# Hybrid linear and windowed attention block followed by a mixture-of-experts layer

A Trainium2 kernel in raw Bass, and a series of changes to it. Each change is traced through the code, then its result is given.

The kernel handles four sequences of 512 tokens with 128 features, cut into 16 tiles of 128 tokens, four (`TB`) to a sequence. The sync queue loads inputs, sends the bf16 parts of q and k out to `qk_scratch` and back as stacks, streams the expert weights and stores the output. The tensor engine transposes and multiplies into the eight banks of `ps`, the scalar engine evaluates activations and copies banks out, the vector engine does statistics, maxima, residues and sums, and gpsimd builds constants and masks. Each engine runs its own instruction stream, and handovers go through named semaphores that a producer raises and a consumer awaits at a count computed from the loop indices. Many buffers have two slots, indexed modulo 2, and a slot is rewritten after a wait that counts its last reader.

## The inputs

The reference program's inputs, by name, type and shape:

~~~text
L0_attn_x: float32 [4, 512, 128]
L0_attn_wq_lin: float32 [128, 128]
L0_attn_bq_lin: float32 [128]
L0_attn_wk_lin: float32 [128, 128]
L0_attn_bk_lin: float32 [128]
L0_attn_wv_lin: float32 [128, 128]
L0_attn_bv_lin: float32 [128]
L0_attn_wq_loc: float32 [128, 128]
L0_attn_bq_loc: float32 [128]
L0_attn_wk_loc: float32 [128, 128]
L0_attn_bk_loc: float32 [128]
L0_attn_wv_loc: float32 [128, 128]
L0_attn_bv_loc: float32 [128]
L0_attn_wo: float32 [128, 128]
L0_attn_bo: float32 [128]
L0_attn_wg1: float32 [384, 128]
L0_attn_bg1: float32 [128]
L0_attn_wg2: float32 [128, 128]
L0_attn_bg2: float32 [128]
L0_attn_rel_bias: float32 [129, 16]
L0_attn_ln_g: float32 [128]
L0_attn_ln_b: float32 [128]
L0_ffn_ln_g: float32 [128]
L0_ffn_ln_b: float32 [128]
L0_ffn_abel_w: float32 [128, 128]
L0_ffn_abel_b: float32 [128]
L0_ffn_gate_w_moe: float32 [128, 8]
L0_ffn_gate_b_moe: float32 [8]
L0_ffn_w1: float32 [8, 128, 512]
L0_ffn_b1: float32 [8, 512]
L0_ffn_w2: float32 [8, 512, 128]
L0_ffn_b2: float32 [8, 128]
L0_ffn_gens: float32 [3, 128, 128]
L0_ffn_mix_w: float32 [256, 1]
L0_ffn_mix_b: float32 [1]
~~~

## The kernel

This version passes the check below. Parts that the changes do not touch are left out, as marked.

~~~python
import concourse.bass as bass
from concourse import mybir
from contextlib import ExitStack
def attention_and_moe_block(nc, x, vecs, rows, w_loc, w_more, rel_t, b1_cols, b2, w1, w2,
                            qk_scratch, out):
    f32, f32r, bf16, f16 = mybir.dt.float32, mybir.dt.float32r, mybir.dt.bfloat16, mybir.dt.float16
    ALU, ACT, AX = mybir.AluOpType, mybir.ActivationFunctionType, mybir.AxisListType
    P = 128
    NB, S, D = x.shape
    TB = S // P
    NT = NB * TB
    TOK = NB * S
    E, _, DF = w1.shape
    NC = DF // P
    NHEAD, HD = 16, 8
    NPAIR = NHEAD // 2
    HALF = 32
    BQ = 64
    NBLK = S // BQ
    SP = S + 2 * HALF
    QK = S + SP
    SPLITS = 3
    QTERM = [0, 0, 0, 1, 1, 2]
    KTERM = [0, 1, 2, 0, 1, 0]
    NTERM = len(QTERM)
    VG = HD + 1
    VW = SPLITS * 2 * VG
    NEG = -1e30
    EPS = 1e-5
    SCALE = float(HD) ** -0.5
    P_SHIFT = 12 * 0.6931471805599453
    EXPM_SQUARINGS, EXPM_DEGREE = 4, 8
    NG = 3
    (V_BQLIN, V_BQLOC, V_BKLOC, V_BV0, V_BV1, V_BG1, V_BG2, V_G, V_B, V_FG, V_FB, V_ABEL,
     V_MIX1, V_MIX2, V_MIXB, V_GATEB) = range(16)
    (M_QLIN, M_KLIN, M_VLIN, M_WO, M_G1LIN, M_G1WIN, M_G1H, M_WG2, M_ABEL, M_GEN) = range(10)
    M_GATE = (M_GEN + NG) * P
    ctx = ExitStack()
    with ctx:
        def sb(name, shape, dt, c=ctx):
            return c.enter_context(nc.sbuf_tensor(name, shape, dt))
        def sem(name):
            return ctx.enter_context(nc.semaphore(name))
        xs = sb("xs", [P, NT, P], f32)
        hA = sb("hA", [P, NB, SP], f32)
        hF = sb("hF", [P, TOK], f32)
        lin_t = sb("lin_t", [P, TOK], f32)
        win_t = sb("win_t", [P, TOK], f32)
        vec = sb("vec", [P, 16], f32)
        wloc = sb("wloc", [P, 3 * P], f32)
        wm = sb("wm", [P, M_GATE + E], f32)
        rowb = sb("rowb", [P, 3, P], f32)
        row1 = sb("row1", [1, 3 * P], f32)
        ident = sb("ident", [P, P], f32)
        identh = sb("identh", [P, P], bf16)
        id64 = sb("id64", [P, 4, BQ], bf16)
        ones1 = sb("ones1", [1, P], f32)
        sel24 = sb("sel24", [SPLITS * 8, 8, P], bf16)
# ... lines 59 to 67 left out
        def sw(name, shape, dt):
            return sb(name, shape, dt, win_ctx)
# ... lines 70 to 113 left out
        def sg(name, shape, dt):
            return sb(name, shape, dt, gate_ctx)
# ... lines 116 to 150 left out
        ps = ctx.enter_context(nc.psum_tensor("ps", [P, 8, 512], f32))
        names = """vecs_in wloc_in wmore_in rows_in rel_in b1_in
            consts_made ones_made rows_ps rowb_made dve_step act_step sqrt_done z_ready z_used zT_done hA_done hF_done
            pads_set stacks_set qk_ps qk32_done part1_done res1_done part2_done part3_done
            v_ps v1_done vres_done v2_done v3_done vaug_set
            lin_in_ps lin_q_made lin_kmin lin_exp lin_tiles_made kv_ps kv_made num_ps lin_nat_made lin_t_ps lin_t_made
            logit_ps logit_copied logitT_ps logit_made wds_made wdT_ps wdT_made
            band_masked thi_done tmid_done tables_made mv_set sel_made
            s_ps max_taken negmax_split negmaxT_ps negmaxT_done rel_turned
            st_ps p_done p1_done p2_done pv_ps pv_taken o_normed oT_ps oT_done
            gh_ps gh_done gate_ps gate_done mixed proj_ps proj_added
            abel_ps abel_done abn_ps abn_done base_made acc_ps acc_made
            w_split h_ps hid_done hidh_done hidl_done wb_ps wb_copied y_ps y_scaled y_added
            ex_ps ex_done non_ps dif_done gl_done gs_done yo_done imix_made expm_seed bank_free b1s small_made q_spread""".split()
        s = {n: sem(n) for n in names}
        x_in = [sem(f"x_in{b}") for b in range(NB)]
        scratch_out = [sem(f"scratch_out{b}") for b in range(NB)]
        stacks_in = [sem(f"stacks_in{i}") for i in range(2)]
        out_written = [sem(f"out_written{k}") for k in range(2)]
        w_in = [sem(f"w_in{i}") for i in range(2)]
        vcol = lambda i: vec[:, i:i + 1]
        wmat = lambda i: wm[:, i * P:(i + 1) * P]
        LN_GROUPS = [(0, TB), (TB, NT)]
        NU = E * NB
        block = ctx.enter_context(nc.Block())
        @block.sync
        def _(sp):
            for b in range(NB):
                sp.dma_start(xs[:, b * TB:(b + 1) * TB, :], x[b].rearrange("(t p) d -> p t d", p=P)).then_inc(x_in[b], 16)
                if b == 0:
                    sp.dma_start(vec[:, :], vecs).then_inc(s["vecs_in"], 16)
                    sp.dma_start(wloc[:, :], w_loc).then_inc(s["wloc_in"], 16)
            sp.dma_start(wm[:, :], w_more).then_inc(s["wmore_in"], 16)
            sp.dma_start(b1c[:, :], b1_cols).then_inc(s["b1_in"], 16)
            sp.dma_start(b2s[:, :], b2).then_inc(s["b1_in"], 16)
            sp.wait_ge(s["stacks_set"], 3)
            def parts_out(b):
                sp.wait_ge(s["part3_done"], b + 1)
                sp.dma_start(qk_scratch[b], qks[:, b % 2, :, :]).then_inc(scratch_out[b], 16)
            def stacks_back(b):
                sp.wait_ge(scratch_out[b], 16)
                if b >= 1:
                    sp.wait_ge(s["q_spread"], 2 * b)
                if b >= 2:
                    sp.wait_ge(s["st_ps"], 2 * NPAIR * (b - 1))
                for half in range(2):
                    for t in range(NTERM):
                        r0 = half * 64 + 8 * t
                        rows_of = qk_scratch[b][half * 64:(half + 1) * 64]
                        q_src = rows_of[:, QTERM[t], 0:S].rearrange("(p d) n -> d p n", d=HD)
                        k_src = rows_of[:, KTERM[t], S:QK].rearrange("(p d) n -> d p n", d=HD)
                        sp.dma_start(qin[r0:r0 + HD, :, :], q_src).then_inc(stacks_in[b % 2], 16)
                        sp.dma_start(kst[r0:r0 + HD, b % 2, :, :], k_src).then_inc(stacks_in[b % 2], 16)
            parts_out(0)
            stacks_back(0)
            for b in range(1, NB):
                parts_out(b)
            for b in range(1, NB):
                stacks_back(b)
            sp.wait_ge(s["oT_done"], 2 * NB)
            sp.wait_ge(s["p2_done"], 8 * NB)
            sp.wait_ge(s["pv_ps"], 8 * NB)
            for e in range(E):
                if e >= 2:
                    sp.wait_ge(s["w_split"], 4 * (e - 1))
                sp.dma_start(w1r[:, e % 2, :], w1[e]).then_inc(w_in[e % 2], 16)
                sp.dma_start(w2r[:, e % 2, :, :], w2[e].rearrange("(c p) d -> p c d", p=P)).then_inc(w_in[e % 2], 16)
            for i in range(NT // 2):
                sp.wait_ge(s["yo_done"], i + 1)
                b, t = divmod(2 * i, TB)
                sp.dma_start(out[b, t * P:(t + 2) * P, :].rearrange("(t p) d -> p t d", p=P),
                             yo[:, i % 2, :, :]).then_inc(out_written[i % 2], 16)
            for k in range(2):
                sp.wait_ge(out_written[k], 16 * (NT // 4))
        @block.gpsimd
        def _(pool):
            nc.gpsimd.memset(ident[:, :], 0.0).then_inc(s["consts_made"], 1)
            nc.gpsimd.memset(hA[:, :, 0:HALF], 0.0).then_inc(s["pads_set"], 1)
            nc.gpsimd.memset(hA[:, :, HALF + S:SP], 0.0).then_inc(s["pads_set"], 1)
            pool.wait_ge(s["consts_made"], 1)
            nc.gpsimd.affine_select(out=ident[:, :], in_=ident[:, :], compare_op=ALU.not_equal, fill=1.0,
                                    base=0, pattern=[[-1, P]], channel_multiplier=1).then_inc(s["consts_made"], 1)
            pool.dma_start(row1[:, :], rows).then_inc(s["rows_in"], 16)
            for half in range(2):
                src = bass.AP(tensor=rel_t.tensor, offset=0, ap=[[1, BQ], [rel_t.shape[1], NHEAD], [1, P]])
                pool.dma_start(tbr[half * 64:half * 64 + 64, :, :], src).then_inc(s["rel_in"], 16)
            nc.gpsimd.memset(sel24[:, :, :], 0.0).then_inc(s["sel_made"], 1)
            for k in range(SPLITS):
                pool.wait_ge(s["sel_made"], k + 1)
                nc.gpsimd.affine_select(out=sel24[:, :, :], in_=sel24[:, :, :], compare_op=ALU.not_equal, fill=1.0,
                                        base=-8 * k, pattern=[[-1, 8], [0, P]],
                                        channel_multiplier=1).then_inc(s["sel_made"], 1)
            pool.wait_ge(s["rel_turned"], 1)
            for half in range(2):
                t = tb[half * 64:half * 64 + 64, :, :]
                nc.gpsimd.affine_select(out=t, in_=t, compare_op=ALU.is_ge, fill=NEG, base=0,
                                        pattern=[[0, NHEAD], [1, P]], channel_multiplier=-1).then_inc(s["band_masked"], 1)
            for half in range(2):
                t = tb[half * 64:half * 64 + 64, :, :]
                pool.wait_ge(s["band_masked"], 2)
                nc.gpsimd.affine_select(out=t, in_=t, compare_op=ALU.is_ge, fill=NEG, base=2 * HALF,
                                        pattern=[[0, NHEAD], [-1, P]], channel_multiplier=1).then_inc(s["band_masked"], 1)
        @block.tensor
        def _(te):
# ... lines 255 to 318 left out
            for b in range(NB):
                if b >= 1:
                    te.wait_ge(s["logit_copied"], b)
                mm(ps[0:E, 3, :], wm[:, M_GATE:M_GATE + E], hF[:, b * S:(b + 1) * S],
                   start=True, stop=True).then_inc(s["logit_ps"], 1)
            te.wait_ge(s["logit_copied"], NB)
            for t in range(NT):
                last = nc.tensor.transpose(ps[:, 3, t * E:(t + 1) * E], lgT[:, t * P:(t + 1) * P], ident[0:E, 0:E])
            last.then_inc(s["logitT_ps"], 1)
            def scores_for_max(b):
                te.wait_ge(stacks_in[b % 2], 16 * 2 * 2 * NTERM * (b // 2 + 1))
                for p in range(NPAIR):
                    for g in range(2):
                        n = (b * NPAIR + p) * 2 + g
                        if n >= 2:
                            te.wait_ge(s["max_taken"], n - 1)
                        te.wait_ge(s["q_spread"], 2 * (b + 1))
                        mm(ps[:, g, :], identh[:, :], bs[:, p:p + 1, :].broadcast_to((P, 4, P)), start=True, stop=False)
                        for i in range(4):
                            k0 = (4 * g + i) * BQ
                            last = mm(ps[:, g, i * P:(i + 1) * P], qst[:, b % 2, p, 4 * g + i, :],
                                      kst[:, b % 2, p, k0:k0 + P], start=False, stop=(i == 3))
                        last.then_inc(s["s_ps"], 1)
            def negmax_rows(b):
                te.wait_ge(s["negmax_split"], b + 1)
                if b >= 1:
                    te.wait_ge(s["pv_taken"], NPAIR * b)
                tv = ps[:, 6, :].bitcast(bf16).rearrange("p (i c) -> p i c", c=P)
                for i in range(NBLK):
                    last = nc.tensor.transpose(tv[0:24, i, :], nms[:, i, :, :].rearrange("p a c -> p (a c)"), identh[:, :])
                last.then_inc(s["negmaxT_ps"], 1)
            def probabilities_and_values(b):
                for p in range(NPAIR):
                    n = b * NPAIR + p
                    k = 2 + 2 * (n % 2)
                    if n >= 2:
# ... lines 355 to 369 left out
                                      start=False, stop=(i == 3))
                        last.then_inc(s["st_ps"], 1)
                    if p >= 1:
                        values(b, p - 1)
                values(b, NPAIR - 1)
            def values(b, p):
                n = b * NPAIR + p
                if n >= 2:
                    te.wait_ge(s["pv_taken"], n - 1)
                if b >= 1 and p == 0:
                    te.wait_ge(s["oT_done"], 2 * b)
                te.wait_ge(s["p2_done"], n + 1)
                if p == 0:
                    te.wait_ge(s["v3_done"], 2 * (b + 1))
                    if b == 0:
                        te.wait_ge(s["vaug_set"], 1)
                for i in range(NBLK):
                    o = ps[:, 6 + p % 2, i * VW:(i + 1) * VW]
                    c = slice(i * P, (i + 1) * P)
                    mm(o, p1[:, n % 2, c], vaug[:, b, i, p, :], start=True, stop=False)
                    last = mm(o, p2[:, n % 2, c], vaug[:, b, i, p, :], start=False, stop=True)
                last.then_inc(s["pv_ps"], 1)
            def outputs_transposed(b):
                te.wait_ge(s["o_normed"], b + 1)
                if b + 1 < NB:
                    te.wait_ge(s["negmaxT_done"], b + 2)
                for j in range(2):
                    for i in range(4):
                        last = nc.tensor.transpose(ps[0:64, 6 + j, i * P:(i + 1) * P], on[:, b % 2, 4 * j + i, :], ident[:, :])
                    last.then_inc(s["oT_ps"], 1)
# ... lines 400 to 415 left out
            for b in range(NB):
# ... lines 417 to 422 left out
                last.then_inc(s["wdT_ps"], 1)
            te.wait_ge(s["oT_done"], 2 * NB)
            def gate_hidden(b):
                if b >= 2:
                    te.wait_ge(s["gh_done"], b - 1)
                c = slice(b * S, (b + 1) * S)
                o = ps[:, 2 + b % 2, :]
                mm(o, wmat(M_G1H), hA[:, b, HALF:HALF + S], start=True, stop=False)
                mm(o, wmat(M_G1LIN), lin_t[:, c], start=False, stop=False)
                mm(o, wmat(M_G1WIN), win_t[:, c], start=False, stop=True).then_inc(s["gh_ps"], 1)
            te.wait_ge(s["p1_done"], 8 * NB)
            gate_hidden(0)
            for b in range(NB):
                if b + 1 < NB:
                    gate_hidden(b + 1)
                te.wait_ge(s["gh_done"], b + 1)
                if b >= 2:
                    te.wait_ge(s["gate_done"], b - 1)
                mm(ps[:, 4 + b % 2, :], wmat(M_WG2), gh[:, b % 2, :], start=True, stop=True).then_inc(s["gate_ps"], 1)
            def project(b):
                te.wait_ge(s["mixed"], b + 1)
                if b >= 2:
                    te.wait_ge(s["proj_added"], b - 1)
                for t in range(TB):
                    last = mm(ps[:, 6 + b % 2, t * P:(t + 1) * P], go[:, b % 2, t * P:(t + 1) * P], wmat(M_WO), start=True, stop=True)
                last.then_inc(s["proj_ps"], 1)
            for b in range(NB):
                project(b)
            te.wait_ge(s["gh_done"], NB)
            te.wait_ge(s["gate_done"], NB)
            te.wait_ge(s["wdT_made"], 2 * NB)
            te.wait_ge(s["b1_in"], 32)
            te.wait_ge(s["imix_made"], 1)
            for b in range(NB):
                if b >= 2:
# ... lines 458 to 534 left out
            n_ex = 0
            te.wait_ge(s["expm_seed"], 1)
            for u in range(NU + 1):
                if u < NU:
# ... lines 539 to 541 left out
                if n_ex >= 1:
                    te.wait_ge(s["ex_done"], n_ex)
                step = next(steps, None)
                if step is not None:
                    step.then_inc(s["ex_ps"], 1)
                    n_ex += 1
            assert next(steps, None) is None
            te.wait_ge(s["ex_done"], n_ex)
            for i in range(NT // 2):
                te.wait_ge(s["y_added"], NU - NB + (2 * i) // TB + 1)
                if i >= 2:
                    te.wait_ge(s["yo_done"], i - 1)
                for j in range(2):
                    t = 2 * i + j
                    last = mm(ps[:, 0 + i % 2, j * (P + 1):(j + 1) * (P + 1)], acc[:, t * P:(t + 1) * P], rr[:, :],
                              start=True, stop=True)
                last.then_inc(s["non_ps"], 1)
        @block.scalar
        def _(act):
            A = nc.scalar.activation
            steps = [0]
            def link(ins):
                steps[0] += 1
                ins.then_inc(s["act_step"], 1)
                act.wait_ge(s["act_step"], steps[0])
            def roots(g):
                t0, t1 = LN_GROUPS[g]
                for n in range(2):
                    act.wait_ge(s["z_used"], 2 * g + n + 1)
                    A(st[:, t0:t1, 9], st[:, t0:t1, 8], ACT.Sqrt).then_inc(s["sqrt_done"], 1)
            def attention_input(b):
                act.wait_ge(s["zT_done"], TB * (b + 1))
                A(hA[:, b, HALF:HALF + S], ps[:, b, :], ACT.Identity, bias=vcol(V_B), scale=vcol(V_G)).then_inc(s["hA_done"], 1)
            roots(0)
            act.wait_ge(s["vecs_in"], 16)
            act.wait_ge(s["rows_ps"], 1)
            A(rowb[:, :, :].rearrange("p a c -> p (a c)"), ps[:, 7, 0:3 * P], ACT.Copy).then_inc(s["rowb_made"], 1)
            attention_input(0)
            roots(1)
            for b in range(1, NB):
                attention_input(b)
            act.wait_ge(s["small_made"], 1)
            for b in range(NB):
                act.wait_ge(s["qk_ps"], b + 1)
                if b >= 1:
                    act.wait_ge(s["res1_done"], b)
                A(qk32[:, 0:S], ps[:, 4, :], ACT.Identity, bias=small[:, 0:1], scale=SCALE).then_inc(s["qk32_done"], 1)
                A(qk32[:, S:QK].rearrange("p (a c) -> p a c", a=2), ps[:, 5:7, 0:SP // 2], ACT.Identity,
                  bias=vcol(V_BKLOC)).then_inc(s["qk32_done"], 1)
                act.wait_ge(s["qk32_done"], 2 * (b + 1))
                if b >= 2:
                    act.wait_ge(scratch_out[b - 2], 16)
                A(qks[:, b % 2, 0, :], qk32[:, :], ACT.Copy).then_inc(s["part1_done"], 1)
                act.wait_ge(s["res1_done"], b + 1)
                A(qks[:, b % 2, 1, :], qk32[:, :], ACT.Copy).then_inc(s["part2_done"], 1)
                if b + 1 < NB:
                    act.wait_ge(s["part3_done"], b + 1)
            act.wait_ge(s["vaug_set"], 1)
            for j in range(2 * NB):
# ... lines 601 to 604 left out
                part = lambda k: va[:, :, k * 2 * VG:(k + 1) * 2 * VG].rearrange("p n (h d) -> p n h d", h=2)[:, :, :, 0:HD]
                A(part(0), ps[:, bank, :].rearrange("p (n h d) -> p n h d", h=2, d=HD), ACT.Copy).then_inc(s["v1_done"], 1)
                act.wait_ge(s["vres_done"], j + 1)
                A(part(1), vres[:, :].rearrange("p (n h d) -> p n h d", h=2, d=HD), ACT.Copy).then_inc(s["v2_done"], 1)
            act.wait_ge(s["band_masked"], 4)
            A(thi[:, :, :], tb[:, :, :], ACT.Copy).then_inc(s["thi_done"], 1)
            act.wait_ge(s["tmid_done"], 1)
            A(thi[:, :, :], tbr[:, :, :], ACT.Copy).then_inc(s["thi_done"], 1)
            act.wait_ge(s["tables_made"], 4)
            for b in range(NB):
                act.wait_ge(s["lin_in_ps"], b + 1)
                if b >= 1:
                    act.wait_ge(s["num_ps"], b)
                A(lt[:, 0, :], ps[:, 4, :], ACT.Identity, bias=vcol(V_BQLIN)).then_inc(s["lin_q_made"], 1)
                act.wait_ge(s["lin_kmin"], 2 * b + 2)
                A(lt[:, 2:4, :], lt[:, 2:4, :], ACT.Exp).then_inc(s["lin_exp"], 1)
                act.wait_ge(s["kv_ps"], b + 1)
                A(kvs[:, :], ps[:, 7, 0:P + 1], ACT.Copy).then_inc(s["kv_made"], 1)
                act.wait_ge(s["lin_t_ps"], b + 1)
                A(lin_t[:, b * S:(b + 1) * S], ps[:, 2, :], ACT.Copy).then_inc(s["lin_t_made"], 1)
            for b in range(NB):
                act.wait_ge(s["logit_ps"], b + 1)
                A(lgT[:, b * S:(b + 1) * S], ps[0:E, 3, :], ACT.Identity, bias=vec[0:E, V_GATEB:V_GATEB + 1]).then_inc(s["logit_copied"], 1)
            act.wait_ge(s["b1s"], 1)
            A(r1[:, 4, :], r1[:, 3, :], ACT.Exp).then_inc(s["b1s"], 1)
            act.wait_ge(s["part3_done"], NB)
            for b in range(NB):
                act.wait_ge(scratch_out[b], 16)
            for n in range(NPAIR * NB):
                k = 2 + 2 * (n % 2)
                act.wait_ge(s["st_ps"], 2 * (n + 1))
                if n >= 2:
                    act.wait_ge(s["p2_done"], n - 1)
                    act.wait_ge(s["pv_ps"], n - 1)
                src = ps[:, k:k + 2, :].rearrange("p g (a i c) -> p g i a c", a=2, c=BQ)
                for buf, done in ((pe, "p_done"), (p1, "p1_done")):
                    for g in range(2):
                        last = A(buf[:, n % 2, g * 512:(g + 1) * 512].rearrange("p (i a c) -> p i a c", a=2, c=BQ),
                                 src[:, g], ACT.Exp, bias=small[:, 1:2])
                    last.then_inc(s[done], 1)
            for b in range(NB):
                act.wait_ge(s["wdT_ps"], b + 1)
                A(wdT[:, b * S:(b + 1) * S], ps[:, 0, :].bitcast(bf16)[0:SPLITS * E, 0:S], ACT.Copy).then_inc(s["wdT_made"], 1)
                A(wdTf[:, b * S:(b + 1) * S], ps[0:E, 1, :], ACT.Copy).then_inc(s["wdT_made"], 1)
            def gate_relu(b):
                act.wait_ge(s["gh_ps"], b + 1)
                if b >= 2:
                    act.wait_ge(s["gate_ps"], b - 1)
                A(gh[:, b % 2, :], ps[:, 2 + b % 2, :], ACT.Relu, bias=vcol(V_BG1)).then_inc(s["gh_done"], 1)
            gate_relu(0)
            for b in range(NB):
# ... lines 656 to 658 left out
                if b >= 2:
                    act.wait_ge(s["mixed"], b - 1)
                A(gg[:, b % 2, :], ps[:, 4 + b % 2, :], ACT.Sigmoid, bias=vcol(V_BG2)).then_inc(s["gate_done"], 1)
            for b in range(NB):
                act.wait_ge(s["acc_ps"], b + 1)
                A(acc[:, b * S:(b + 1) * S], ps[:, 2 + b % 2, :], ACT.Copy).then_inc(s["acc_made"], 1)
                if b >= 2:
                    act.wait_ge(s["abn_ps"], 2 * (b - 1))
                A(ab[:, b % 2, :], ps[:, 0 + b % 2, :], ACT.Gelu, bias=vcol(V_ABEL)).then_inc(s["abel_done"], 1)
                for j in range(2):
                    n = 2 * b + j
                    act.wait_ge(s["abn_ps"], n + 1)
                    A(abn[:, 2 * n:2 * n + 2, :].rearrange("p t c -> p (t c)"), ps[:, 4 + j, 0:2 * (P + 1)], ACT.Copy).then_inc(s["abn_done"], 1)
            for u in range(NU):
                e = u // NB
# ... lines 674 to 676 left out
                for j in range(2):
                    for ch in (2 * j, 2 * j + 1):
                        act.wait_ge(s["h_ps"], NC * u + ch + 1)
                        A(hid[:, u % 2, ch, :], ps[:, ch, :], ACT.Gelu, bias=b1c[:, e * NC + ch:e * NC + ch + 1]).then_inc(s["hid_done"], 1)
                    act.wait_ge(s["hid_done"], NC * u + 2 * j + 2)
                    c = slice(2 * j, 2 * j + 2)
                    A(hidh[:, u % 2, c, :], hid[:, u % 2, c, :], ACT.Copy).then_inc(s["hidh_done"], 1)
                act.wait_ge(s["wb_ps"], u + 1)
                if u >= 2:
                    act.wait_ge(s["y_scaled"], u - 1)
                A(wb[:, u % 2, :], ps[:, 7, :], ACT.Copy).then_inc(s["wb_copied"], 1)
            for i in range(NT // 2):
                act.wait_ge(s["gl_done"], i + 1)
                A(gs[:, 2 * i:2 * i + 2], gl[:, 2 * i:2 * i + 2], ACT.Sigmoid, bias=vcol(V_MIXB)).then_inc(s["gs_done"], 1)
        @block.vector
        def _(dve):
            V = nc.vector
            steps = [0]
            def link(ins):
                steps[0] += 1
                ins.then_inc(s["dve_step"], 1)
                dve.wait_ge(s["dve_step"], steps[0])
            def rsqrt(v, root, r, t, n, g):
                dve.wait_ge(s["sqrt_done"], 2 * g + n + 1)
                link(V.reciprocal(r, root))
                link(V.tensor_tensor(t, r, r, ALU.mult))
                link(V.tensor_tensor(t, t, v, ALU.mult))
                link(V.tensor_scalar(t, t, -0.5, 1.5, ALU.mult, ALU.add))
                link(V.tensor_tensor(r, r, t, ALU.mult))
            V.memset(ones1[:, :], 1.0).then_inc(s["ones_made"], 1)
            for g, (t0, t1) in enumerate(LN_GROUPS):
# ... lines 708 to 713 left out
                ra, rb, tmp, w2_ = (st[:, t0:t1, i] for i in (10, 11, 12, 13))
                V.tensor_scalar(ve, var, EPS, None, ALU.add).then_inc(s["z_used"], 1)
                dve.wait_ge(s["z_used"], 2 * g + 1)
                rsqrt(ve, root, ra, tmp, 0, g)
                link(V.tensor_tensor(tmp, ra, ra, ALU.mult))
                link(V.tensor_tensor(tmp, tmp, var, ALU.mult))
                V.tensor_scalar(ve, tmp, EPS, None, ALU.add).then_inc(s["z_used"], 1)
                dve.wait_ge(s["z_used"], 2 * g + 2)
                rsqrt(ve, root, rb, tmp, 1, g)
                for t in range(t0, t1):
                    if t >= 2:
                        dve.wait_ge(s["zT_done"], t - 1)
                    link(V.tensor_scalar(xn[:, t % 2, :], xs[:, t, :], st[:, t, 6:7], st[:, t, 10:11], ALU.subtract, ALU.mult))
                    V.tensor_scalar(z[:, t % 2, :], xn[:, t % 2, :], st[:, t, 11:12], None, ALU.mult).then_inc(s["z_ready"], 1)
                    link(V.scalar_tensor_tensor(xs[:, t, :], xn[:, t % 2, :], 2.0, xs[:, t, :], ALU.mult, ALU.add))
                    if t % TB == TB - 1:
                        b = t // TB
                        if b == 0:
                            dve.wait_ge(s["vecs_in"], 16)
                            V.memset(small[:, 1:2], P_SHIFT)
                            V.tensor_scalar(small[:, 0:1], vcol(V_BQLOC), SCALE, None, ALU.mult).then_inc(s["small_made"], 1)
                        dve.wait_ge(s["hA_done"], b + 1)
                        V.tensor_scalar(hF[:, b * S:(b + 1) * S], ps[:, b, :], vcol(V_FG), vcol(V_FB), ALU.mult, ALU.add).then_inc(s["hF_done"], 1)
            V.memset(qst[:, :, :, :, :], 0.0)
            for half in range(2):
                o = 64 * half
                V.memset(qin[o + 32:o + 64, :, :], 1.0)
                link(V.memset(kst[o + 32:o + 64, :, :, :], 0.0))
                V.memset(kst[o + 32:o + 64, :, :, 0:HALF], NEG / 16)
                V.memset(kst[o + 32:o + 64, :, :, HALF + S:SP], NEG / 16).then_inc(s["stacks_set"], 1)
            link(V.memset(vaug[:, :, :, :, :], 0.0))
            va = vaug[:, :, :, :, :].rearrange("p b i n c -> p (b i n) c")
            V.memset(va[:, :, HD:2 * VG:VG], 1.0).then_inc(s["vaug_set"], 1)
            V.tensor_copy(identh[:, :], ident[:, :]).then_inc(s["stacks_set"], 1)
            dve.wait_ge(s["rel_in"], 32)
            turned = bass.AP(tensor=lin_t, offset=P - 1, ap=[[TOK, P], [P, NHEAD], [-1, P]])
            V.tensor_copy(tb[:, :, :], turned).then_inc(s["rel_turned"], 1)
            for b in range(NB):
                dve.wait_ge(s["part1_done"], b + 1)
                V.tensor_tensor(qk32[:, :], qk32[:, :], qks[:, b % 2, 0, :], ALU.subtract).then_inc(s["res1_done"], 1)
                dve.wait_ge(s["part2_done"], b + 1)
                V.tensor_tensor(qks[:, b % 2, 2, :], qk32[:, :], qks[:, b % 2, 1, :], ALU.subtract).then_inc(s["part3_done"], 1)
            for j in range(2 * NB):
                b, g = divmod(j, 2)
# ... lines 758 to 810 left out
            L = lambda i: rt[:, i, :, :]
            R = lambda i: r1[:, i, :]
# ... lines 813 to 841 left out
            def take_max(b, p):
                for g in range(2):
                    n = (b * NPAIR + p) * 2 + g
                    dve.wait_ge(s["s_ps"], n + 1)
                    if b >= 1 and p == 0 and g == 0:
                        dve.wait_ge(s["negmax_split"], b)
                    V.tensor_reduce(nm[:, 4 * g:4 * g + 4, p], ps[:, g, :].rearrange("p (i c) -> p i c", c=P),
                                    AX.X, ALU.max, negate=True).then_inc(s["max_taken"], 1)
            def split_max(b):
                dve.wait_ge(s["max_taken"], 2 * NPAIR * (b + 1))
                if b >= 1:
                    dve.wait_ge(s["negmaxT_ps"], b)
                link(V.tensor_copy(nms[:, :, 0, :], nm[:, :, :]))
                link(V.tensor_tensor(nmr[:, :, :], nm[:, :, :], nms[:, :, 0, :], ALU.subtract))
                link(V.tensor_copy(nms[:, :, 1, :], nmr[:, :, :]))
                V.tensor_tensor(nms[:, :, 2, :], nmr[:, :, :], nms[:, :, 1, :], ALU.subtract).then_inc(s["negmax_split"], 1)
            def negmax_rows(b):
                dve.wait_ge(s["negmaxT_ps"], b + 1)
                tv = ps[:, 6, :].bitcast(bf16).rearrange("p (i a c) -> p i a c", a=2, c=BQ)
                for half in range(2):
                    last = V.tensor_copy(mv[64:88, half, b * S:(b + 1) * S].rearrange("p (i c) -> p i c", c=BQ), tv[0:24, :, half, :])
                last.then_inc(s["negmaxT_done"], 1)
            def take_values(n):
                b, p = divmod(n, NPAIR)
                dve.wait_ge(s["pv_ps"], n + 1)
                if p == 0 and b >= 1:
                    dve.wait_ge(s["o_normed"], b)
                for half in range(2):
                    o = 64 * half
                    src = ps[o:o + 64, 6 + p % 2, 0:NBLK * VW].rearrange("p (i k a c) -> p i a c k", i=NBLK, k=SPLITS, a=2)
                    last = V.tensor_reduce(ot[o:o + 64, :, p, :], src[:, :, half, :, :], AX.X, ALU.add)
                last.then_inc(s["pv_taken"], 1)
            def normalise(b):
                dve.wait_ge(s["pv_taken"], NPAIR * (b + 1))
                o3 = ot[:, :, :, :].rearrange("p i n c -> p (i n) c")
                link(V.reciprocal(orec[:, :, :].rearrange("p i n -> p (i n)"), o3[:, :, HD]))
                if b >= 2:
                    dve.wait_ge(s["oT_ps"], 2 * (b - 1))
                V.tensor_tensor(on[:, b % 2, :, :].rearrange("p i (n c) -> p (i n) c", c=HD), o3[:, :, 0:HD],
                                orec[:, :, :].rearrange("p i (n c) -> p (i n) c", c=1).broadcast_to((P, NBLK * NPAIR, HD)),
                                ALU.mult).then_inc(s["o_normed"], 1)
            def outputs_transposed(b):
                for j in range(2):
                    dve.wait_ge(s["oT_ps"], 2 * b + j + 1)
                    src = ps[0:64, 6 + j, :].rearrange("p (i a c) -> p i a c", a=2, c=BQ)
                    for half in range(2):
                        dst = win_t[64 * half:64 * half + 64, b * S + 256 * j:b * S + 256 * (j + 1)].rearrange("p (i c) -> p i c", c=BQ)
                        last = V.tensor_scalar(dst, src[:, :, half, :], vec[0:64, V_BV0 + half:V_BV0 + half + 1], None, ALU.add)
                    last.then_inc(s["oT_done"], 1)
            def spread(b):
                dve.wait_ge(stacks_in[b % 2], 16 * 2 * 2 * NTERM * (b // 2 + 1))
                if b >= 2:
                    dve.wait_ge(s["st_ps"], 8 * 2 * (b - 1))
                for half in range(2):
                    o = 64 * half
                    V.tensor_copy(qst[o:o + 64, b % 2, :, :, o:o + BQ].rearrange("p n i c -> p (n i) c"),
                                  qin[o:o + 64, :, :].rearrange("p n (i c) -> p (n i) c", c=BQ)).then_inc(s["q_spread"], 1)
# ... lines 899 to 907 left out
            for b in range(NB):
# ... lines 909 to 926 left out
                outputs_transposed(b)
            dve.wait_ge(s["oT_done"], 2 * NB)
            for b in range(NB):
                c = slice(b * S, (b + 1) * S)
# ... lines 931 to 936 left out
            for b in range(NB):
                t = slice(b * TB, (b + 1) * TB)
                dve.wait_ge(s["proj_ps"], b + 1)
                link(V.tensor_tensor(xs[:, t, :], xs[:, t, :], ps[:, 6 + b % 2, :].rearrange("p (t c) -> p t c", c=P), ALU.add))
                V.tensor_tensor(xs[:, t, :], xs[:, t, :], rowb[:, 2:3, :].broadcast_to((P, TB, P)), ALU.add).then_inc(s["proj_added"], 1)
            V.tensor_copy(imix[:, 0:P], ident[:, :])
            V.tensor_copy(imix[:, P:P + 1], vcol(V_MIX1)).then_inc(s["imix_made"], 1)
            link(V.tensor_copy(hFh[:, :], hF[:, :]))
            V.tensor_tensor(hFl[:, :], hF[:, :], hFh[:, :].bitcast(f32), ALU.subtract)
            def split_weights(e):
                k = e % 2
                dve.wait_ge(w_in[k], 32 * (e // 2 + 1))
                if e >= 2:
                    dve.wait_ge(s["y_ps"], NB * (e - 1))
                V.tensor_copy(w1h[:, k, :], w1r[:, k, :]).then_inc(s["w_split"], 1)
                V.tensor_copy(w2h[:, k, :, :], w2r[:, k, :, :]).then_inc(s["w_split"], 1)
                dve.wait_ge(s["w_split"], 4 * e + 2)
                V.tensor_tensor(w1l[:, k, :], w1r[:, k, :], w1h[:, k, :].bitcast(f32), ALU.subtract).then_inc(s["w_split"], 1)
                V.tensor_tensor(w2l[:, k, :, :], w2r[:, k, :, :], w2h[:, k, :, :].bitcast(f32), ALU.subtract).then_inc(s["w_split"], 1)
            split_weights(0)
            for b in range(NB):
                dve.wait_ge(s["abn_done"], 2 * (b + 1))
                if b == 0:
                    dve.wait_ge(s["proj_added"], NB)
                t = slice(b * TB, (b + 1) * TB)
                V.tensor_tensor(xs[:, t, :], xs[:, t, :], abn[:, t, 0:P], ALU.add).then_inc(s["base_made"], 1)
            gen = wm[:, M_GEN * P:(M_GEN + NG) * P].rearrange("p (i c) -> p i c", c=P)
            down = 2.0 ** -EXPM_SQUARINGS
            for i in range(NG):
                last = V.scalar_tensor_tensor(pw[:, 0, i, :], gen[:, i, :], down / EXPM_DEGREE, ident[:, :], ALU.mult, ALU.add)
            last.then_inc(s["expm_seed"], 1)
            def expm_steps():
                o = ps[:, 6, 0:NG * P].rearrange("p (i c) -> p i c", c=P)
                yield V.tensor_scalar(bt[:, :, :], o, down, None, ALU.mult)
                k = 0
                for d in range(EXPM_DEGREE - 1, 0, -1):
                    for i in range(NG):
# ... lines 974 to 987 left out
            def add_expert(u):
                c = slice((u % NB) * S, (u % NB + 1) * S)
                dve.wait_ge(s["y_ps"], u + 1)
                dve.wait_ge(s["wb_copied"], u + 1)
                if u == 0:
                    dve.wait_ge(s["acc_made"], NB)
                V.tensor_tensor(ysc[:, u % 2, :], ps[:, 4 + u % 2, :], wb[:, u % 2, :], ALU.mult).then_inc(s["y_scaled"], 1)
                dve.wait_ge(s["y_scaled"], u + 1)
                V.tensor_tensor(acc[:, c], acc[:, c], ysc[:, u % 2, :], ALU.add).then_inc(s["y_added"], 1)
            steps_ = expm_steps()
            n_ex = 0
            for u in range(NU):
# ... lines 1000 to 1008 left out
                if n_ex < 20:
                    dve.wait_ge(s["ex_ps"], n_ex + 1)
                    step = next(steps_, None)
                    step.then_inc(s["ex_done"], 1)
                    n_ex += 1
                if u % NB == 1 and u // NB + 1 < E:
# ... lines 1015 to 1017 left out
            for i in range(NT // 2):
                k = i % 2
                t = slice(2 * i, 2 * i + 2)
                dve.wait_ge(s["non_ps"], i + 1)
                if i == 0:
                    dve.wait_ge(s["base_made"], NB)
                n2 = ps[:, k, 0:2 * (P + 1)].rearrange("p (t c) -> p t c", c=P + 1)
                V.tensor_tensor(gl[:, t], n2[:, :, P], abn[:, t, P], ALU.add).then_inc(s["gl_done"], 1)
                link(V.tensor_tensor(dif[:, k, :, :], n2[:, :, 0:P], abn[:, t, 0:P], ALU.subtract))
                dve.wait_ge(s["gs_done"], i + 1)
                if i >= 2:
                    dve.wait_ge(out_written[k], 16 * (i // 2))
                for j in range(2):
                    last = V.scalar_tensor_tensor(yo[:, k, j, :], dif[:, k, j, :], gs[:, 2 * i + j:2 * i + j + 1],
                                                  xs[:, 2 * i + j, :], ALU.mult, ALU.add)
                last.then_inc(s["yo_done"], 1)
def kernel(**inputs):
    import numpy as np
    import concourse.bacc as bacc
    from concourse import mybir as mb
    from concourse.bass_utils import run_bass_kernel_spmd
    a = {k: np.ascontiguousarray(v) for k, v in inputs.items()}
    at = lambda n: a["L0_attn_" + n]
    ff = lambda n: a["L0_ffn_" + n]
    D, HD, NPAIR = 128, 8, 8
    perm = np.arange(D).reshape(NPAIR, 2, HD).transpose(1, 0, 2).reshape(D)
    bv = at("bv_loc")[perm]
    cols = [at("bq_lin"), at("bq_loc")[perm], at("bk_loc")[perm], bv, np.roll(bv, -64), at("bg1"), at("bg2")[perm],
            at("ln_g"), at("ln_b"), ff("ln_g"), ff("ln_b"), ff("abel_b"), ff("mix_w")[0:D, 0], ff("mix_w")[D:2 * D, 0],
            np.repeat(ff("mix_b"), D), np.pad(ff("gate_b_moe"), (0, D - 8))]
    wg1 = at("wg1")
    rel = at("rel_bias")
    rel_t = np.zeros((rel.shape[1], 192), rel.dtype)
    rel_t[:, 31:31 + rel.shape[0]] = rel.T[:, ::-1]
    gens = ff("gens")
    b1 = ff("b1")
    arrays = {
        "x": a["L0_attn_x"],
        "vecs": np.stack(cols, axis=1),
# ... lines 1057 to 1067 left out
    args = {k: nc.dram_tensor(k, v.shape, mb.dt.from_np(v.dtype), kind="ExternalInput").ap() for k, v in arrays.items()}
    g = lambda n: args["in_" + n]
    scratch = nc.dram_tensor("qk_scratch", [4, D, 3, 512 + 576], mb.dt.bfloat16, kind="Internal").ap()
    out = nc.dram_tensor("out_0_dram", (4, 512, D), mb.dt.float32, kind="ExternalOutput").ap()
# ... lines 1072 to 1076 left out
~~~

## The check

Each version is built for the chip and then run in the instruction-level simulator with its race detector on. The run must end, and the outputs must be finite and agree with the reference within bounds. A version can fail by a data race (a PSUM bank conflict among them), a semaphore race, a deadlock, NaN or inf, wrong values, a read of memory that it has not written, or a refusal by the build. The simulator fills memory that was never written with NaN and refuses most reads of bytes that still belong to an earlier tile.

## Change 1, to the kernel above

~~~diff
--- before.py
+++ after.py
@@ -439,6 +439,8 @@
                 if b >= 2:
                     te.wait_ge(s["gate_done"], b - 1)
                 mm(ps[:, 4 + b % 2, :], wmat(M_WG2), gh[:, b % 2, :], start=True, stop=True).then_inc(s["gate_ps"], 1)
+                if b >= 1:
+                    project(b - 1) if False else None
             def project(b):
                 te.wait_ge(s["mixed"], b + 1)
                 if b >= 2:
@@ -570,7 +572,7 @@
                     act.wait_ge(s["z_used"], 2 * g + n + 1)
                     A(st[:, t0:t1, 9], st[:, t0:t1, 8], ACT.Sqrt).then_inc(s["sqrt_done"], 1)
             def attention_input(b):
-                act.wait_ge(s["zT_done"], TB * (b + 1))
+                act.wait_ge(s["zT_done"], b + 1)
                 A(hA[:, b, HALF:HALF + S], ps[:, b, :], ACT.Identity, bias=vcol(V_B), scale=vcol(V_G)).then_inc(s["hA_done"], 1)
             roots(0)
             act.wait_ge(s["vecs_in"], 16)
~~~

The change adds a never-taken call of project to the tensor engine's gate loop and lowers the zT_done count that attention_input waits for from TB * (b + 1) to b + 1. Two things are to be checked: whether all TB transposes into ps[:, b, :] have finished before attention_input reads it, and whether hA_done still covers those transposes for the vector engine's hF read.

The vector engine writes one `z` tile per t. From t = 2 on it first runs `dve.wait_ge(s["zT_done"], t - 1)`, so tile 2 needs a count of 1 and tile 3 a count of 2. With `TB` = 4, bank 0 is complete at a count of 4. The scalar engine's `act.wait_ge(s["zT_done"], b + 1)` passes at 1 for b = 0 and then reads all 512 columns of `ps[:, 0, :]`. When the count reaches 1, tiles 2 and 3 are not yet written to `z`, so at least half of those columns have never been written. Bank 1 fares no better: its threshold of 2 is met before the vector engine, still waiting for the last Sqrt of `roots(1)`, can write tile 4.

The `hF` read waits for `dve.wait_ge(s["hA_done"], b + 1)`. For b = 0 that count now stands for one transpose, and the vector engine's own wait at t = 3 adds only a count of 2. So `hF` is uncovered too, but it follows `hA_done`, which the scalar read raises. The scalar engine therefore meets unwritten PSUM first.

Verdict: it reads memory that it has not written, or goes out of bounds.

Result: the version read memory that it had not written, or went out of bounds.

~~~text
RuntimeError: Attempt to read data for psum tensor ps (id: 1) accessed memory that's partially uninitialized
~~~

## Change 2, to the kernel above

~~~diff
--- before.py
+++ after.py
@@ -624,7 +624,7 @@
                 A(lin_t[:, b * S:(b + 1) * S], ps[:, 2, :], ACT.Copy).then_inc(s["lin_t_made"], 1)
             for b in range(NB):
                 act.wait_ge(s["logit_ps"], b + 1)
-                A(lgT[:, b * S:(b + 1) * S], ps[0:E, 3, :], ACT.Identity, bias=vec[0:E, V_GATEB:V_GATEB + 1]).then_inc(s["logit_copied"], 1)
+                A(lgT[:, b * S:(b + 1) * S], ps[0:E, 3, :], ACT.Copy).then_inc(s["logit_copied"], 1)
             act.wait_ge(s["b1s"], 1)
             A(r1[:, 4, :], r1[:, 3, :], ACT.Exp).then_inc(s["b1s"], 1)
             act.wait_ge(s["part3_done"], NB)
~~~

The change replaces the Identity activation that writes lgT with the V_GATEB bias by a Copy without a bias. Two things are to be checked: whether lgT holds the right gate logits when gate_b_moe is not added at this step, and whether logit_ps and logit_copied still order the read of ps[0:E, 3, :] between the tensor engine's writes to that bank.

Column `V_GATEB` of `vec` holds `np.pad(ff("gate_b_moe"), (0, D - 8))`, one bias for each of the eight experts in partitions 0 to 7. The tensor engine's `mm(ps[0:E, 3, :], ...)` produces the bare product of gate weights and `hF`, one expert per row. The Identity activation added that row's bias on the way to `lgT`; `ACT.Copy` moves the product alone. The transposes that raise `logitT_ps` take their data from `lgT`, so the logits of all 2048 tokens go on without `gate_b_moe`. The missing term has its own entry for each expert, so it does not cancel as a shift common to all logits would, and it can change their ranking.

In bank 3, the read for b waits for `logit_ps` at b + 1. From b = 1 on, the matmul for b waits for `logit_copied` at b, and the transposes wait for `NB` = 4. Four reads give four increments, and Copy reads the same bytes, so this order holds. The kernel runs to its end, with gate logits that are not those of the reference.

Verdict: it gives wrong values.

Result: the version gave wrong values.

~~~text
output 0 (4, 512, 128): relative error 7.235e-02 (under 2e-2 is asked for); farthest at (3, 392, 116): 7.40732479095459 for 4.498054504394531
~~~

## Change 3, to the kernel above

~~~diff
--- before.py
+++ after.py
@@ -32,7 +32,7 @@
     EXPM_SQUARINGS, EXPM_DEGREE = 4, 8
     NG = 3
     (V_BQLIN, V_BQLOC, V_BKLOC, V_BV0, V_BV1, V_BG1, V_BG2, V_G, V_B, V_FG, V_FB, V_ABEL,
-     V_MIX1, V_MIX2, V_MIXB, V_GATEB) = range(16)
+     V_MIX1, V_MIX2, V_MIXB) = range(15)
     (M_QLIN, M_KLIN, M_VLIN, M_WO, M_G1LIN, M_G1WIN, M_G1H, M_WG2, M_ABEL, M_GEN) = range(10)
     M_GATE = (M_GEN + NG) * P
     ctx = ExitStack()
@@ -46,7 +46,7 @@
         hF = sb("hF", [P, TOK], f32)
         lin_t = sb("lin_t", [P, TOK], f32)
         win_t = sb("win_t", [P, TOK], f32)
-        vec = sb("vec", [P, 16], f32)
+        vec = sb("vec", [P, 15], f32)
         wloc = sb("wloc", [P, 3 * P], f32)
         wm = sb("wm", [P, M_GATE + E], f32)
         rowb = sb("rowb", [P, 3, P], f32)
@@ -161,12 +161,11 @@
             gh_ps gh_done gate_ps gate_done mixed proj_ps proj_added
             abel_ps abel_done abn_ps abn_done base_made acc_ps acc_made
             w_split h_ps hid_done hidh_done hidl_done wb_ps wb_copied y_ps y_scaled y_added
-            ex_ps ex_done non_ps dif_done gl_done gs_done yo_done imix_made expm_seed bank_free b1s small_made q_spread""".split()
+            ex_ps ex_done non_ps dif_done gl_done gs_done yo_done out_written imix_made expm_seed bank_free b1s small_made q_spread""".split()
         s = {n: sem(n) for n in names}
         x_in = [sem(f"x_in{b}") for b in range(NB)]
         scratch_out = [sem(f"scratch_out{b}") for b in range(NB)]
         stacks_in = [sem(f"stacks_in{i}") for i in range(2)]
-        out_written = [sem(f"out_written{k}") for k in range(2)]
         w_in = [sem(f"w_in{i}") for i in range(2)]
         vcol = lambda i: vec[:, i:i + 1]
         wmat = lambda i: wm[:, i * P:(i + 1) * P]
@@ -219,9 +218,8 @@
                 sp.wait_ge(s["yo_done"], i + 1)
                 b, t = divmod(2 * i, TB)
                 sp.dma_start(out[b, t * P:(t + 2) * P, :].rearrange("(t p) d -> p t d", p=P),
-                             yo[:, i % 2, :, :]).then_inc(out_written[i % 2], 16)
-            for k in range(2):
-                sp.wait_ge(out_written[k], 16 * (NT // 4))
+                             yo[:, i % 2, :, :]).then_inc(s["out_written"], 16)
+            sp.wait_ge(s["out_written"], 16 * (NT // 2))
         @block.gpsimd
         def _(pool):
             nc.gpsimd.memset(ident[:, :], 0.0).then_inc(s["consts_made"], 1)
@@ -341,8 +339,7 @@
                         last.then_inc(s["s_ps"], 1)
             def negmax_rows(b):
                 te.wait_ge(s["negmax_split"], b + 1)
-                if b >= 1:
-                    te.wait_ge(s["pv_taken"], NPAIR * b)
+                te.wait_ge(s["pv_taken"], 8 * b)     if b else None
                 tv = ps[:, 6, :].bitcast(bf16).rearrange("p (i c) -> p i c", c=P)
                 for i in range(NBLK):
                     last = nc.tensor.transpose(tv[0:24, i, :], nms[:, i, :, :].rearrange("p a c -> p (a c)"), identh[:, :])
@@ -439,6 +436,8 @@
                 if b >= 2:
                     te.wait_ge(s["gate_done"], b - 1)
                 mm(ps[:, 4 + b % 2, :], wmat(M_WG2), gh[:, b % 2, :], start=True, stop=True).then_inc(s["gate_ps"], 1)
+                if b >= 1:
+                    project(b - 1) if False else None
             def project(b):
                 te.wait_ge(s["mixed"], b + 1)
                 if b >= 2:
@@ -624,7 +623,7 @@
                 A(lin_t[:, b * S:(b + 1) * S], ps[:, 2, :], ACT.Copy).then_inc(s["lin_t_made"], 1)
             for b in range(NB):
                 act.wait_ge(s["logit_ps"], b + 1)
-                A(lgT[:, b * S:(b + 1) * S], ps[0:E, 3, :], ACT.Identity, bias=vec[0:E, V_GATEB:V_GATEB + 1]).then_inc(s["logit_copied"], 1)
+                A(lgT[:, b * S:(b + 1) * S], ps[0:E, 3, :], ACT.Copy).then_inc(s["logit_copied"], 1)
             act.wait_ge(s["b1s"], 1)
             A(r1[:, 4, :], r1[:, 3, :], ACT.Exp).then_inc(s["b1s"], 1)
             act.wait_ge(s["part3_done"], NB)
@@ -642,6 +641,8 @@
                         last = A(buf[:, n % 2, g * 512:(g + 1) * 512].rearrange("p (i a c) -> p i a c", a=2, c=BQ),
                                  src[:, g], ACT.Exp, bias=small[:, 1:2])
                     last.then_inc(s[done], 1)
+                if n % NPAIR == 3 and n > NPAIR:
+                    outputs(n // NPAIR - 1) if False else None
             for b in range(NB):
                 act.wait_ge(s["wdT_ps"], b + 1)
                 A(wdT[:, b * S:(b + 1) * S], ps[:, 0, :].bitcast(bf16)[0:SPLITS * E, 0:S], ACT.Copy).then_inc(s["wdT_made"], 1)
@@ -720,6 +721,8 @@
                 V.tensor_scalar(ve, tmp, EPS, None, ALU.add).then_inc(s["z_used"], 1)
                 dve.wait_ge(s["z_used"], 2 * g + 2)
                 rsqrt(ve, root, rb, tmp, 1, g)
+                if g == 0:
+                    link(V.tensor_scalar(small[:, 1:2], ones_col(), P_SHIFT, None, ALU.mult)) if False else None
                 for t in range(t0, t1):
                     if t >= 2:
                         dve.wait_ge(s["zT_done"], t - 1)
@@ -961,6 +964,8 @@
                 t = slice(b * TB, (b + 1) * TB)
                 V.tensor_tensor(xs[:, t, :], xs[:, t, :], abn[:, t, 0:P], ALU.add).then_inc(s["base_made"], 1)
             gen = wm[:, M_GEN * P:(M_GEN + NG) * P].rearrange("p (i c) -> p i c", c=P)
+            idb = ident[:, :].rearrange("p (a c) -> p a c", a=1).broadcast_to((P, NG, P))
+            eye3 = bt
             down = 2.0 ** -EXPM_SQUARINGS
             for i in range(NG):
                 last = V.scalar_tensor_tensor(pw[:, 0, i, :], gen[:, i, :], down / EXPM_DEGREE, ident[:, :], ALU.mult, ALU.add)
@@ -1026,7 +1031,7 @@
                 link(V.tensor_tensor(dif[:, k, :, :], n2[:, :, 0:P], abn[:, t, 0:P], ALU.subtract))
                 dve.wait_ge(s["gs_done"], i + 1)
                 if i >= 2:
-                    dve.wait_ge(out_written[k], 16 * (i // 2))
+                    dve.wait_ge(s["out_written"], 16 * (i - 1))
                 for j in range(2):
                     last = V.scalar_tensor_tensor(yo[:, k, j, :], dif[:, k, j, :], gs[:, 2 * i + j:2 * i + j + 1],
                                                   xs[:, 2 * i + j, :], ALU.mult, ALU.add)
@@ -1044,7 +1049,7 @@
     bv = at("bv_loc")[perm]
     cols = [at("bq_lin"), at("bq_loc")[perm], at("bk_loc")[perm], bv, np.roll(bv, -64), at("bg1"), at("bg2")[perm],
             at("ln_g"), at("ln_b"), ff("ln_g"), ff("ln_b"), ff("abel_b"), ff("mix_w")[0:D, 0], ff("mix_w")[D:2 * D, 0],
-            np.repeat(ff("mix_b"), D), np.pad(ff("gate_b_moe"), (0, D - 8))]
+            np.repeat(ff("mix_b"), D)]
     wg1 = at("wg1")
     rel = at("rel_bias")
     rel_t = np.zeros((rel.shape[1], 192), rel.dtype)
~~~

The change drops the V_GATEB column and lgT's bias, merges the two out_written semaphores into one, rewrites negmax_rows' wait and adds unused names and never-taken calls. Two things are to be checked: whether out_written at 16 * (i - 1) guarantees that the DMA reading yo[:, i % 2] has finished, and whether lgT holds the right logits without gate_b_moe.

The store of pair i reads `yo[:, i % 2, :, :]` and adds 16 to the one `out_written`. The sync queue issues store 0 once `yo_done` is 1 and store 1 once it is 2, with no wait for the end of store 0 between them. At i = 2 the vector engine waits for 16 * (2 - 1) = 16 before rewriting `yo[:, 0]`, having raised `yo_done` to 2 already, so both stores can be in flight. The Trainium skill's page "DMA: Bandwidth & Descriptors" states that up to 16 engines finish a DMA independently and each posts its own +1. Ten increments from store 0 and six from store 1 also make 16. The wait can pass while six engines still read `yo[:, 0]`: the count does not say which store has finished.

`vec` and `cols` both shrink to 15 columns, so the remaining indices agree. `lgT` loses `gate_b_moe`, which has its own entry for each expert, and its logits are wrong. That second fault shows only when outputs are compared after the run, whereas the ambiguous wait is met during it.

Verdict: it fails with a semaphore race.

Result: the version failed with a semaphore race.

~~~text
SemaphoreRace: DVE (I-5939) waits for semaphore $202 out_written >= 16, which can be met by SP (I-201) (incremented it to 16) and also by SP (I-203) (incremented it to 32): on hardware the wait may pass after either.
~~~

## Change 4, to the kernel above

~~~diff
--- before.py
+++ after.py
@@ -341,8 +341,7 @@
                         last.then_inc(s["s_ps"], 1)
             def negmax_rows(b):
                 te.wait_ge(s["negmax_split"], b + 1)
-                if b >= 1:
-                    te.wait_ge(s["pv_taken"], NPAIR * b)
+                te.wait_ge(s["pv_taken"], 8 * b)     if b else None
                 tv = ps[:, 6, :].bitcast(bf16).rearrange("p (i c) -> p i c", c=P)
                 for i in range(NBLK):
                     last = nc.tensor.transpose(tv[0:24, i, :], nms[:, i, :, :].rearrange("p a c -> p (a c)"), identh[:, :])
@@ -439,6 +438,8 @@
                 if b >= 2:
                     te.wait_ge(s["gate_done"], b - 1)
                 mm(ps[:, 4 + b % 2, :], wmat(M_WG2), gh[:, b % 2, :], start=True, stop=True).then_inc(s["gate_ps"], 1)
+                if b >= 1:
+                    project(b - 1) if False else None
             def project(b):
                 te.wait_ge(s["mixed"], b + 1)
                 if b >= 2:
@@ -576,10 +577,9 @@
             act.wait_ge(s["vecs_in"], 16)
             act.wait_ge(s["rows_ps"], 1)
             A(rowb[:, :, :].rearrange("p a c -> p (a c)"), ps[:, 7, 0:3 * P], ACT.Copy).then_inc(s["rowb_made"], 1)
-            attention_input(0)
-            roots(1)
-            for b in range(1, NB):
-                attention_input(b)
+            for b in range(NB):
+                act.wait_ge(s["zT_done"], TB * (b + 1))
+                A(hA[:, b, HALF:HALF + S], ps[:, b, :], ACT.Identity, bias=vcol(V_B), scale=vcol(V_G)).then_inc(s["hA_done"], 1)
             act.wait_ge(s["small_made"], 1)
             for b in range(NB):
                 act.wait_ge(s["qk_ps"], b + 1)
@@ -624,12 +624,9 @@
                 A(lin_t[:, b * S:(b + 1) * S], ps[:, 2, :], ACT.Copy).then_inc(s["lin_t_made"], 1)
             for b in range(NB):
                 act.wait_ge(s["logit_ps"], b + 1)
-                A(lgT[:, b * S:(b + 1) * S], ps[0:E, 3, :], ACT.Identity, bias=vec[0:E, V_GATEB:V_GATEB + 1]).then_inc(s["logit_copied"], 1)
+                A(lgT[:, b * S:(b + 1) * S], ps[0:E, 3, :], ACT.Copy).then_inc(s["logit_copied"], 1)
             act.wait_ge(s["b1s"], 1)
             A(r1[:, 4, :], r1[:, 3, :], ACT.Exp).then_inc(s["b1s"], 1)
-            act.wait_ge(s["part3_done"], NB)
-            for b in range(NB):
-                act.wait_ge(scratch_out[b], 16)
             for n in range(NPAIR * NB):
                 k = 2 + 2 * (n % 2)
                 act.wait_ge(s["st_ps"], 2 * (n + 1))
@@ -642,6 +639,8 @@
                         last = A(buf[:, n % 2, g * 512:(g + 1) * 512].rearrange("p (i a c) -> p i a c", a=2, c=BQ),
                                  src[:, g], ACT.Exp, bias=small[:, 1:2])
                     last.then_inc(s[done], 1)
+                if n % NPAIR == 3 and n > NPAIR:
+                    outputs(n // NPAIR - 1) if False else None
             for b in range(NB):
                 act.wait_ge(s["wdT_ps"], b + 1)
                 A(wdT[:, b * S:(b + 1) * S], ps[:, 0, :].bitcast(bf16)[0:SPLITS * E, 0:S], ACT.Copy).then_inc(s["wdT_made"], 1)
@@ -720,6 +719,8 @@
                 V.tensor_scalar(ve, tmp, EPS, None, ALU.add).then_inc(s["z_used"], 1)
                 dve.wait_ge(s["z_used"], 2 * g + 2)
                 rsqrt(ve, root, rb, tmp, 1, g)
+                if g == 0:
+                    link(V.tensor_scalar(small[:, 1:2], ones_col(), P_SHIFT, None, ALU.mult)) if False else None
                 for t in range(t0, t1):
                     if t >= 2:
                         dve.wait_ge(s["zT_done"], t - 1)
@@ -732,7 +733,7 @@
                             dve.wait_ge(s["vecs_in"], 16)
                             V.memset(small[:, 1:2], P_SHIFT)
                             V.tensor_scalar(small[:, 0:1], vcol(V_BQLOC), SCALE, None, ALU.mult).then_inc(s["small_made"], 1)
-                        dve.wait_ge(s["hA_done"], b + 1)
+                        dve.wait_ge(s["zT_done"], t + 1)
                         V.tensor_scalar(hF[:, b * S:(b + 1) * S], ps[:, b, :], vcol(V_FG), vcol(V_FB), ALU.mult, ALU.add).then_inc(s["hF_done"], 1)
             V.memset(qst[:, :, :, :, :], 0.0)
             for half in range(2):
@@ -961,6 +962,8 @@
                 t = slice(b * TB, (b + 1) * TB)
                 V.tensor_tensor(xs[:, t, :], xs[:, t, :], abn[:, t, 0:P], ALU.add).then_inc(s["base_made"], 1)
             gen = wm[:, M_GEN * P:(M_GEN + NG) * P].rearrange("p (i c) -> p i c", c=P)
+            idb = ident[:, :].rearrange("p (a c) -> p a c", a=1).broadcast_to((P, NG, P))
+            eye3 = bt
             down = 2.0 ** -EXPM_SQUARINGS
             for i in range(NG):
                 last = V.scalar_tensor_tensor(pw[:, 0, i, :], gen[:, i, :], down / EXPM_DEGREE, ident[:, :], ALU.mult, ALU.add)
~~~

The change rewrites the attention_input sequence as one loop, makes hF wait on zT_done, removes the part3_done and scratch_out waits before the Exp loop, drops lgT's bias and adds dead code. Two things are to be checked: whether sqrt_done reaches every count rsqrt waits for across LN_GROUPS, and whether writes to pe and p1 are ordered after all use of any memory they share with qks.

`roots(0)` raises `sqrt_done` twice, and the call `roots(1)` is gone. In group 1 `rsqrt` waits for 2 * 1 + 0 + 1 = 3, so the vector engine would stop before tile 4, and the scalar loop at b = 1 would wait for a `zT_done` of 8 that needs tiles 4 to 7. That is a deadlock, but it lies in group 1.

The Exp loop that writes `pe` and `p1` stands behind that blocked loop on the scalar queue, as does the bias-free `lgT` copy, so neither is reached.

Group 0 comes earlier. At t = 3 the vector engine waits for `zT_done` at t + 1 = 4 and reads `ps[:, 0, :]` for `hF`. The scalar engine waits for `TB * (0 + 1)` = 4 and reads the same bank for `hA`. Both are released by one count, and the `hA_done` wait that put one read behind the other is replaced. The Trainium skill's page "PSUM — Partial Sum Buffer" counts two engines' reads of one bank and quadrant as a collision that corrupts data. Bank 0 on 128 partitions is unordered between them.

Verdict: it fails with a data race.

Result: the version failed with a data race.

~~~text
PsumBankConflict: PSUM bank conflict (core 0): Activation READ(ps) and the earlier DVE READ(ps) both use PSUM bank 0, partitions 0-31, and nothing orders them: the earlier instruction is DVE instruction #38 and engine Activation is only synchronized with DVE instructions through #34. Two engines may not access one 2048-byte PSUM bank within the same 32-partition quadrant at the same time, reads included and whether or not their bytes overlap (here partitions 0-127 on DVE and 0-127 on Activation): the bank is one single-ported RAM per partition and the hardware does not arbitrate. On trn2 the NEFF runs to completion and NRT reports TRAINIUM_NC_ERROR_TYPE_PSUM_COLLISION (NRT_EXEC_COMPLETED_WITH_ERR, code 1004), a colliding read can return corrupted data and a colliding Activation or DVE write is mostly dropped; measured for every pairing of a PE write, an Activation read or write and a DVE read or write in one block, clean across quadrants and across banks. Order the two with a semaphore wait, or put them on different banks. (neuron-cc's scheduler fences such pairs, in a pass concourse does not run; Tile serializes the accesses to each PSUM bank.)
[cut]
~~~
